# A change to a kernel

A Trainium2 kernel in raw Bass. Each change is traced through the code before it is run; then its result is given, and at the end why.

## The inputs

From the reference program:

~~~python
kernel_name = 'mk_adaln_d1_jaxref_r8_9651f8'
~~~

The reference program's inputs, by name, type and shape:

~~~text
L0_attn_x: float32 [16, 256, 128]
L0_attn_Wq: float32 [128, 128]
L0_attn_bq: float32 [128]
L0_attn_Wk: float32 [128, 128]
L0_attn_bk: float32 [128]
L0_attn_Wv: float32 [128, 128]
L0_attn_bv: float32 [128]
L0_attn_Wo: float32 [128, 128]
L0_attn_bo: float32 [128]
L0_attn_W1: float32 [128, 512]
L0_attn_b1: float32 [512]
L0_attn_W2: float32 [512, 128]
L0_attn_b2: float32 [128]
L0_attn_g1: float32 [128]
L0_attn_beta1: float32 [128]
L0_attn_g2: float32 [128]
L0_attn_beta2: float32 [128]
L0_ffn_W_r: float32 [128, 128]
L0_ffn_W_k: float32 [128, 128]
L0_ffn_W_v: float32 [128, 128]
L0_ffn_mu_r: float32 [128]
L0_ffn_mu_k: float32 [128]
L0_c: float32 [16, 128]
L0_wmod: float32 [128, 768]
~~~

## The kernel

This version passes the check below. Parts that the changes do not touch are left out, as marked.

~~~python
from contextlib import ExitStack
import numpy as np
import concourse.bass as bass
from concourse import mybir
F32 = mybir.dt.float32
BF16 = mybir.dt.bfloat16
ALU = mybir.AluOpType
ACT = mybir.ActivationFunctionType
S, L, D = 16, 256, 128
NC = L // 128
H, DH = 16, 8
FF = 4
# ... lines 13 to 17 left out
G1, BETA1, MU, B1, BQ, B2, G2, BETA2, BO, COLS = (S + i for i in (0, 1, 2, 4, 8, 9, 10, 11, 12, 15))
CA, CB, SAMCA, SB, MOVE, KEEP, FIRST, SHIFT, ROW, KINDS = 0, 1, 2, 3, 4, 6, 8, 10, 11, 12
G_ROW, GB_ROW, GATE_ROW = range(3)
R_W, K_W = range(2)
DIRECT = 2
BV_PARTS = ((2, 8), (8, 16))
GM_PARTS = ((0, 2), (2, 6), (6, 11), (11, 16))
LAST = S - 1
def build(nc, a, out, scratch):
    with ExitStack() as ctx:
# ... lines 28 to 31 left out
        banks = [ctx.enter_context(nc.psum_tensor(f"bank{i}", [128, 512], F32)) for i in range(8)]
        kqvo = sb("kqvo", [128, 4, D])
        wk, wq, wv, wo = (kqvo[:, i, :] for i in range(4))
        w12 = sb("w12", [128, 2, FF * 128])
        w1, w2 = w12[:, 0, :], w12[:, 1, :].rearrange("p (f d) -> p f d", f=FF)
        mix_w = sb("mix_w", [128, 3, D])
        wrT, wkT, wvT = (mix_w[:, i, :] for i in range(3))
        cols = sb("cols", [128, COLS])
# ... lines 40 to 45 left out
        ones3 = sb("ones3", [128, 128], BF16)
        bq_col = sb("bq_col", [128, 1])
        b1_cols = sb("b1_cols", [128, FF])
        beta1_b2 = sb("beta1_b2", [128, 1])
        neg1 = sb("neg1", [128, 1])
# ... lines 51 to 57 left out
        raw_mod = sb("raw_mod", [128, 4 * S])
        warm = sb("warm", [128, 128])
        mod_rows = sb("mod_rows", [S, 3, D])
        bv_rows = sb("bv_rows", [S, D])
# ... lines 62 to 66 left out
        bias_parts = sb("bias_parts", [128, D], BF16)
        x_all = sb("x_all", [128, S * NC, D])
        bv_row = sb("bv_row", [128, S, D])
        gm_rows = sb("gm_rows", [128, S, 3, D])
        n1 = [sb(f"n1_{p}", [128, NC, D]) for p in range(2)]
        hT = [sb(f"hT{p}", [128, L]) for p in range(2)]
        exp_k = sb("exp_k", [128, NC, D])
        k_sb = sb("k_sb", [128, NC, D])
        exp_q = sb("exp_q", [128, L])
        relu_q = sb("relu_q", [128, L])
        qT = sb("qT", [128, L])
        a_sb = sb("a_sb", [128, D])
        wv_mod = [sb(f"wv_mod{p}", [128, D]) for p in range(2)]
        wv_plus = [sb(f"wv_plus{p}", [128, D + H]) for p in range(2)]
        mean_r, shift_n1, one_pair = (sb(n, [128, NC]) for n in ("mean_r", "shift_n1", "one_pair"))
# ... lines 82 to 86 left out
        ny = sb("ny", [128, NC, D])
        x1T = sb("x1T", [128, L])
        hid = sb("hid", [128, FF, L])
# ... lines 90 to 109 left out
        NORMS = ("n1", "ny", "z", "n3", "end")
# ... lines 111 to 113 left out
        rstd = {n: sb(f"rstd_{n}", [128, NC]) for n in NORMS}
        x_in = [sem(f"x_in{i}") for i in range(4)]
        cols_loaded, kq_loaded = sem("cols_loaded"), sem("kq_loaded")
        wmod_loaded = [sem(f"wmod_loaded{i}") for i in range(2)]
        wvo_loaded, w12_loaded, mix_loaded = map(sem, ("wvo_loaded", "w12_loaded", "mix_loaded"))
# ... lines 119 to 123 left out
        const_pool, const_dve = sem("const_pool"), sem("const_dve")
        tanh_c_ok, silu_ok = sem("tanh_c_ok"), sem("silu_ok")
        warm_ok, gates_turned, rows_ok, raw_ok = map(sem, ("warm_ok", "gates_turned", "rows_ok", "raw_ok"))
        cols_mm, bv_mm, bias_mm, b1_mm = map(sem, ("cols_mm", "bv_mm", "bias_mm", "b1_mm"))
        bq_ok, b1_ok = sem("bq_ok"), sem("b1_ok")
        parts, cols_ok, bv_ok = sem("parts"), sem("cols_ok"), sem("bv_ok")
        gate_ok, shift_cols, pad_ok = sem("gate_ok"), sem("shift_cols"), sem("pad_ok")
        direct_mm, direct_ok = sem("direct_mm"), sem("direct_ok")
# ... lines 132 to 134 left out
        (hT_ok, x1T_ok, expk_ok, expq_ok, attT_ok, hida_ok, hidb_ok, keep_ok, a_ok, tanh_ok, reluk_ok, ksq_ok) = map(
            sem, ("hT_ok x1T_ok expk_ok expq_ok attT_ok hida_ok hidb_ok keep_ok a_ok tanh_ok reluk_ok "
                 "ksq_ok").split())
# ... lines 138 to 148 left out
        mean_ok, shift_n1_ok, xb_ok, wvg_ok, out_ok, wvp_ok = map(sem, "mean_ok shift_n1_ok xb_ok wvg_ok out_ok wvp_ok".split())
# ... lines 150 to 153 left out
        def chunked(bank):
            return bank[:, 0:NC * D].rearrange("p (c d) -> p c d", c=NC)
# ... lines 156 to 158 left out
        def live(s):
            return 0 <= s < S
        def draining(t):
            return t >= S
# ... lines 163 to 168 left out
        def hidden_bank(t):
            return banks[3] if draining(t) else banks[6]
        def need(eng, signal, count, most=S):
            count = min(count, most)
            if count > 0:
                eng.wait_ge(signal, count)
        block = ctx.enter_context(nc.Block())
        @block.sync
        def _(sp):
# ... lines 178 to 187 left out
            def load_bv(i):
                first, end = BV_PARTS[i]
                sp.dma_start(bv_row[:, first:end, :],
                             scratch["bv"][first:end, :].unsqueeze(0).broadcast_to([128, end - first, D])).then_inc(bv_in[i], 16)
            def load_gm(i):
                first, end = GM_PARTS[i]
# ... lines 194 to 217 left out
        def _(act):
            act.dma_start(cols[:, :], a["cols"]).then_inc(cols_loaded, 16)
            act.wait_ge(const_dve, 2)
            nc.scalar.activation(table_load[:, :], neg1[:, :], ACT.Tanh)
            act.dma_start(bias3[:, :], a["bk"].rearrange("(a d) -> a d", a=1).broadcast_to([3, D])).then_inc(bias_loaded, 16)
            act.wait_ge(cols_loaded, 16)
            nc.scalar.activation(tanh_c[:, :], cols[:, 0:S], ACT.Tanh, scale=0.5).then_inc(tanh_c_ok, 1)
            act.wait_ge(pad_ok, 1)
            act.dma_start(bv_pad[0:1, :], a["bv"].rearrange("(a d) -> a d", a=1)).then_inc(bv_loaded, 16)
            def take_n1(s):
                need(act, aks_mm, s - 1)
                need(act, shift_n1_ok, s + 1)
                if s < 5:
                    act.wait_ge(x_in[(0, 1, 2, 2, 3)[s]], 16)
                for c in range(NC):
                    last = nc.scalar.activation(n1[s % 2][:, c, :], x_all[:, NC * s + c, :], ACT.Identity,
                                                scale=rstd["n1"][:, c:c + 1], bias=shift_n1[:, c:c + 1])
# ... lines 235 to 243 stand in the diff
                need(act, attT_mm, s + 1)
                nc.scalar.activation(attT[:, :], banks[0][:, 0:L], ACT.Copy).then_inc(attT_ok, 1)
            def keep_first(s):
                nc.scalar.activation(keepT[:, :, 0:1], modT[:, FIRST:FIRST + 2, s:s + 1], ACT.Copy)
# ... lines 248 to 266 stand in the diff
                    if sc == 0:
                        act.wait_ge(shift_cols, 2)
                    keep_first(sc)
# ... lines 270 to 307 stand in the diff
                    need(act, reluk_ok, sc + 1)
                    nc.scalar.activation(ksqT[:, :], relu_k[:, :], ACT.Square).then_inc(ksq_ok, 1)
                    need(act, prod_ok, sc)
                    need(act, r_mm, sc + 1)
# ... lines 312 to 324 stand in the diff
                act.wait_ge(relu_signal, count)
                nc.scalar.activation(square[:, part], relu[:, part], ACT.Square).then_inc(signal, 1)
            s13, s14 = LAST - 2, LAST - 1
            whole, c0, c1 = slice(0, L), slice(0, 128), slice(128, L)
            act.wait_ge(x1T_mm, S)
            nc.scalar.activation(x1T[:, :], banks[7][:, 0:L], ACT.Identity, scale=cols[:, G1:G1 + 1],
                                 bias=beta1_b2[:, :]).then_inc(x1T_ok, 1)
            def hidden_of_last(f):
                act.wait_ge((w1a_mm, w1b_mm)[f // 2], S + f % 2)
                nc.scalar.activation(hid[:, f, :], banks[(7, 3, 0, 4)[f]][:, 0:L], ACT.Relu,
                                     bias=b1_cols[:, f:f + 1]).then_inc(hid_last, 1)
            def h2_of(s, tile, signal):
                act.wait_ge(h2T_mm, s + 1)
                nc.scalar.activation(tile[:, 1:1 + L], banks[2][:, 0:L], ACT.Identity, scale=mod_col(CB, s),
                                     bias=mod_col(SB, s)).then_inc(signal, 1)
# ... lines 340 to 344 left out
            for c in range(NC):
                last = nc.scalar.activation(n3[:, c, :], x2[s14 % 3][:, c, :], ACT.Identity, scale=rstd["n3"][:, c:c + 1],
                                            bias=shift_n3[:, c:c + 1])
# ... lines 348 to 354 left out
            def h2_of_last(c):
                act.wait_ge(h2T_last[c], 1)
                nc.scalar.activation(h2[1][:, 1 + c * 128:1 + (c + 1) * 128], banks[(7, 3)[c]][:, 0:128], ACT.Identity,
                                     scale=mod_col(CB, LAST), bias=mod_col(SB, LAST)).then_inc(h2_ok[1], 1)
# ... lines 359 to 361 left out
            def tanh_of_last(c):
                act.wait_ge(r_last[c], 1)
                nc.scalar.activation(tanh_last[:, c, :], banks[(4, 1)[c]][:, c * D:(c + 1) * D], ACT.Tanh,
                                     scale=0.5).then_inc(tanh_last_ok[c], 1)
# ... lines 366 to 380 left out
        def _(pool):
# ... lines 382 to 397 left out
            pool.wait_ge(const_dve, 5)
            def norm_scale(name, count):
                need(pool, mv_ok[name], count)
                nc.gpsimd.tensor_tensor(vare[name][:, :], mv[name][:, :, 1], eps[:, :], ALU.add).then_inc(vare_ok[name], 1)
# ... lines 402 to 404 left out
                nc.gpsimd.tensor_tensor(rstd[name][:, :], vare[name][:, :], power[:, :], ALU.pow).then_inc(rstd_ok[name], 1)
            def first_scale(s):
                norm_scale("n1", s + 1)
                need(pool, rstd_ok["n1"], s + 1)
                nc.gpsimd.tensor_tensor(mean_r[:, :], mv["n1"][:, :, 0], rstd["n1"][:, :], ALU.mult).then_inc(mean_ok, 1)
                need(pool, mean_ok, s + 1)
                need(pool, n1_ok, s)
                nc.gpsimd.tensor_tensor(shift_n1[:, :], one_pair[:, :], mean_r[:, :], ALU.subtract).then_inc(shift_n1_ok, 1)
            def plus_row(s):
                need(pool, wvm_ok, s - 1)
                need(pool, kv_mm, s - 1)
                if s == DIRECT:
                    pool.wait_ge(const_pool, 9)
# ... lines 418 to 424 stand in the diff
                pool.wait_ge(gate_ok, 1)
# ... lines 426 to 431 stand in the diff
                pool.wait_ge(cols_loaded, 16)
                nc.gpsimd.tensor_tensor(gate_cols[:, G_ROW:GB_ROW + 1, :], gates[:, 0:1, :].broadcast_to([128, 2, S]),
                                        cols[:, G2:G2 + 2].unsqueeze(2).broadcast_to([128, 2, S]), ALU.mult)
                nc.gpsimd.tensor_scalar(gate_cols[:, GATE_ROW, :], gates[:, 1, :], 0.5, None, ALU.mult).then_inc(gate_ok, 1)
            def gate_weights(s):
                need(pool, v_mm, s - 3)
                pool.wait_ge(gm_in[part_of(GM_PARTS, s)], 16)
                nc.gpsimd.tensor_tensor(gate_tile(s)[:, :], wvT, gm_rows[:, s, GATE_ROW, :], ALU.mult).then_inc(wvg_ok, 1)
            def x_plus_shift(s, tile):
                pool.wait_ge(gm_in[part_of(GM_PARTS, s)], 16)
                nc.gpsimd.tensor_tensor(tile[:, :, :], x_all[:, NC * s:NC * (s + 1), :],
                                        gm_rows[:, s, GB_ROW:GB_ROW + 1, :].broadcast_to([128, NC, D]),
                                        ALU.add).then_inc(xb_ok, 1)
            def take_out(s):
                need(pool, stored[s % 2], 16 * (s // 2), 16 * S)
                need(pool, prod_ok, s + 1)
# ... lines 448 to 453 stand in the diff
                    gate_columns()
                if live(t - 4) and t < S:
                    if sc == 0:
                        pool.wait_ge(mix_loaded, 16)
                    gate_weights(sc)
                if t == MIX_AT:
                    pool.wait_ge(mix_loaded, 16)
                    pool.wait_ge(cols_loaded, 16)
                    nc.gpsimd.tensor_tensor(mix_now[:, :, :], mix_w[:, 0:2, :],
                                            cols[:, MU:MU + 2].unsqueeze(2).broadcast_to([128, 2, D]),
                                            ALU.mult).then_inc(mixw_ok, 1)
# ... lines 465 to 469 left out
                y_first = t == S
# ... lines 471 to 500 left out
            first, second = slice(0, 1), slice(1, 2)
# ... lines 502 to 510 left out
        def _(dve):
# ... lines 512 to 521 left out
            def norm_stats(name, source):
                for c in range(NC):
                    ins = nc.vector.bn_stats(stats[name][:, c, :], source(c))
                ins.then_inc(stats_ok[name], 1)
            def norm_mv(name, count=None):
                if count is not None:
                    dve.wait_ge(const_dve, 1)
                    need(dve, stats_ok[name], count)
                for c in range(NC):
                    ins = nc.vector.bn_aggr(mv[name][:, c, :], stats[name][:, c, :])
                ins.then_inc(mv_ok[name], 1)
# ... lines 533 to 538 left out
            def x_chunk(t):
                return lambda c: x_all[:, NC * t + c, :]
# ... lines 541 to 552 left out
            nc.vector.tensor_tensor(bq_col[:, :], cols[:, BQ:BQ + 1], banks[6][:, 0:1], ALU.subtract).then_inc(bq_ok, 1)
            dve.wait_ge(bias_loaded, 16)
            nc.vector.scalar_tensor_tensor(bias_k[:, :], bias3[:, :], 1.0, banks[6][0:3, D:2 * D], ALU.add,
                                           ALU.subtract).then_inc(parts, 1)
            def bias_part(i):
                source = rest if i else bias_k
                dve.wait_ge(parts, 2 + 2 * i)
                nc.vector.tensor_copy(high[i][:, :], source[:, :]).then_inc(parts, 1)
                dve.wait_ge(parts, 3 + 2 * i)
                dest = bias_parts[0:3, :] if i else rest[:, :]
                nc.vector.scalar_tensor_tensor(dest, high[i][:, :], part_mask[:, i:i + 1], source[:, :], ALU.mult,
                                               ALU.add).then_inc(parts, 1)
            bias_part(0)
            dve.wait_ge(cols_mm, 1)
            nc.vector.tensor_scalar(modT[:, CA, :], banks[1][:, 0:S], 1.0, None, ALU.add).then_inc(cols_ok, 1)
            dve.wait_ge(cols_ok, 1)
            nc.vector.scalar_tensor_tensor(modT[:, SHIFT, :], banks[1][:, S:2 * S], cols[:, BO:BO + 1], modT[:, CA, :], ALU.add,
                                           ALU.subtract)
# ... lines 571 to 584 stand in the diff
                dve.wait_ge(cols_ok, 4)
                for i in range(2):
                    mu = cols[:, MU + i:MU + i + 1]
                    nc.vector.tensor_scalar(modT[:, FIRST + i, :], modT[:, SB, :], mu, None, ALU.mult)
# ... lines 589 to 614 left out
            def step_end(t):
                sd, sc = t - 2, t - 4
# ... lines 617 to 630 left out
            def mix_half(i, s):
                need(dve, (keep_ok, keepk_ok)[i], s + 1)
                nc.vector.scalar_tensor_tensor(mixT[:, i, :], banks[2][:, 0:L], modT[:, MOVE + i, s:s + 1],
                                               keepT[:, i, :], ALU.mult, ALU.add).then_inc((mix_ok, mixk_ok)[i], 1)
            def step(t):
                sa, sb_, sd, sp_, sc = t, t - 1, t - 2, t - 3, t - 4
# ... lines 637 to 641 left out
                def q_elu():
                    need(dve, expq_ok, sa + 1)
                    nc.vector.scalar_tensor_tensor(qT[:, :], exp_q[:, :], 1.0, relu_q[:, :], ALU.min,
                                                   ALU.add).then_inc(q_ok, 1)
                def attention():
                    need(dve, rden_ok, sb_ + 1)
                    for c in range(NC):
                        last = nc.vector.tensor_tensor(att[:, c, :].rearrange("p (h d) -> p h d", h=H),
                                                       u[:, c, 0:D].rearrange("p (h d) -> p h d", h=H),
                                                       rden[:, c, :].unsqueeze(2).broadcast_to([128, H, DH]), ALU.mult)
                    last.then_inc(att_ok, 1)
                y_first = t == S
# ... lines 654 to 668 stand in the diff
                    need(dve, den_ok, sb_ + 1)
                    nc.vector.reciprocal(rden[:, :, :], den[:, :, :]).then_inc(rden_ok, 1)
                if t == S:
                    attention()
                if draining(t):
# ... lines 674 to 677 left out
                if live(t - 1) and not draining(t):
                    attention()
                if live(t):
                    need(dve, expk_ok, sa + 1)
# ... lines 682 to 687 stand in the diff
                        y_stats()
                        norm_mv("ny", sb_ + 1)
                    middle(sp_)
                    if y_first:
# ... lines 692 to 700 stand in the diff
                if live(t - 3):
                    norm_mv("n3", sp_ + 1)
                if t < 3:
                    q_elu()
                if t == 0:
                    direct_weights(1)
# ... lines 707 to 713 stand in the diff
                if live(t - 1) and not y_first and t != 1:
                    norm_mv("ny", sb_ + 1)
                if t == S:
                    gated(sc)
                if live(t - 3) and not y_first:
                    take_n3(t)
                if live(t):
                    if t == 0:
                        dve.wait_ge(const_pool, 9)
# ... lines 723 to 728 stand in the diff
                    dve.wait_ge(b1_mm, 1)
                    nc.vector.tensor_tensor(b1_cols[:, :], cols[:, B1:B1 + FF], banks[6][:, 0:FF], ALU.subtract).then_inc(b1_ok, 1)
            steps(step)
# ... lines 732 to 737 left out
            def vare_of(name, part, count):
                dve.wait_ge(mv_ok[name], count)
                nc.vector.tensor_scalar(vare[name][:, part], mv[name][:, part, 1], EPS_LN, None, ALU.add).then_inc(vare_last, 1)
# ... lines 741 to 807 left out
        def _(pe):
            pe.wait_ge(warm_ok, 1)
            def keep_warm(count):
                for _ in range(count):
                    nc.tensor.matmul(banks[7][:, 0:128], warm[:, :], warm[:, :], start=True, stop=True)
            keep_warm(WARM)
            def modulation_columns(bank, chunks, first=0):
                for i, chunk in enumerate(chunks, first):
                    last = nc.tensor.matmul(bank[:, i * S:(i + 1) * S], wmod[:, chunk * D:(chunk + 1) * D], siluT[:, :],
                                            start=True, stop=True)
                return last
            pe.wait_ge(kq_loaded, 16)
            pe.wait_ge(cols_loaded, 16)
            nc.tensor.matmul(banks[6][:, 0:1], wq, cols[:, BO:BO + 1], start=True, stop=True)
            nc.tensor.matmul(banks[6][0:3, D:2 * D], cols[:, BO:BO + 3], wk, start=True, stop=True).then_inc(bias_mm, 1)
            keep_warm(1)
            pe.wait_ge(silu_ok, 2)
# ... lines 825 to 850 stand in the diff
            def direct_row(s):
                pe.wait_ge(cols_ok, 3)
                pe.wait_ge(wvo_loaded, 16)
                pe.wait_ge(bv_loaded, 16)
                dest = banks[2][:, s * D:(s + 1) * D]
                nc.tensor.matmul(dest, modT[:, ROW, s:s + 1].broadcast_to([128, 128]), wv, start=True, stop=False)
                nc.tensor.matmul(dest, part128[:, :], bv_pad[:, :], start=False, stop=True).then_inc(direct_mm, 1)
            def transpose_in(bank, tile, signal):
                for c in range(NC):
                    last = nc.tensor.transpose(bank[:, c * 128:(c + 1) * 128], tile[:, c, :], ident[:, :])
                last.then_inc(signal, 1)
            def residual_into(bank, tileT, c):
                return nc.tensor.matmul(bank[:, c * D:(c + 1) * D], tileT[:, c * 128:(c + 1) * 128], ident[:, :],
                                        start=(c == 0), stop=False, is_transpose=True)
            def feed_forward_out(f0, f1):
                for f in range(f0, f1):
                    for c in range(NC):
                        last = nc.tensor.matmul(banks[6][:, c * D:(c + 1) * D], hid[:, f, c * 128:(c + 1) * 128], w2[:, f, :],
                                                start=False, stop=(f == FF - 1 and c == NC - 1))
                return last
# ... lines 871 to 875 left out
            def attention_transposes(s):
                need(pe, att_ok, s + 1)
                need(pe, hT_ok, s + 2)
                need(pe, reluk_ok, s - 3)
                transpose_in(banks[0], att, attT_mm)
            def output_product(s):
                need(pe, attT_ok, s + 1)
                need(pe, ny_ok, s)
                if s == 0:
                    pe.wait_ge(raw_ok, 1)
                for c in range(NC):
                    residual_into(banks[1], hT[s % 2], c)
                    last = nc.tensor.matmul(banks[1][:, c * D:(c + 1) * D], attT[:, c * 128:(c + 1) * 128], wo,
                                            start=False, stop=(c == NC - 1))
                last.then_inc(y_mm, 1)
            def attention_product(s):
                if live(s):
                    need(pe, kvs_ok, s + 1)
                    need(pe, q_ok, s + 1)
                    if s == LAST:
                        need(pe, ny_ok, s)
                    for c in range(NC):
                        last = nc.tensor.matmul(attention_bank(s)[:, c * (D + H):(c + 1) * (D + H)],
                                                qT[:, c * 128:(c + 1) * 128], kvs[:, :], start=True, stop=True)
                    last.then_inc(u_mm, 1)
            def mix_products(t):
                sc = t - 4
                if live(t - 4):
# ... lines 904 to 907 left out
                    nc.tensor.matmul(banks[0][:, 0:L], wkT, mixT[:, 1, :], start=True, stop=True).then_inc(kk_mm, 1)
                    need(pe, mix_ok, sc + 1)
                    need(pe, k_ok, sc + 5)
                    for c in range(NC):
# ... lines 912 to 940 stand in the diff
                    n3_transposes(t)
# ... lines 942 to 1018 stand in the diff
                    need(pe, q_ok, sc + 5)
                    need(pe, prod_ok, sc)
                    for c in range(NC):
# ... lines 1022 to 1036 stand in the diff
                return slice(c * 128, (c + 1) * 128)
            def hidden_of_last(f):
                return nc.tensor.matmul(banks[(7, 3, 0, 4)[f]][:, 0:L], w1[:, f * 128:(f + 1) * 128], x1T[:, :],
                                        start=True, stop=True)
            pe.wait_ge(x1T_ok, S)
            hidden_of_last(0).then_inc(w1a_mm, 1)
            pe.wait_ge(hidb_ok, LAST)
            hidden_of_last(1).then_inc(w1a_mm, 1)
            pe.wait_ge(reluk_ok, s13)
            hidden_of_last(2).then_inc(w1b_mm, 1)
            pe.wait_ge(tanh_ok, s13)
            hidden_of_last(3).then_inc(w1b_mm, 1)
            pe.wait_ge(z1_ok, LAST)
# ... lines 1050 to 1159 left out
~~~

## The check

Each version is built for the chip and then run in the instruction-level simulator with its race detector on. The run must end, and the outputs must be finite and agree with the reference within bounds. A version can fail by a data race, a semaphore race, a deadlock, NaN or inf, wrong values, a read of memory that it has not written, or a refusal by the build. The simulator fills memory that was never written with NaN and refuses most reads of bytes that still belong to an earlier tile. The race detector takes semaphore waits and drains, with what follows from them, as order. Queue order serves between TensorE's matmuls and transposes, except in the row-tile case below; on another engine it does not order a compute instruction's write after an earlier compute instruction's read, whatever the distance. It also counts as data races, when nothing orders them, two engines on one PSUM bank and 32-partition quadrant, reads included; two matmuls from different row tiles of one tiling mode into one bank and quadrant; and two Pool instructions in which different Q7 cores both read or both write the same 16 partitions, the cores being counted from each operand's start partition. A wait on an engine's compute instruction covers its earlier compute instructions. Most reads of SBUF or PSUM bytes last written under another tensor's name are refused, padding included.

## Change 1, to the kernel above

~~~diff
--- before.py
+++ after.py
@@ -235,9 +235,10 @@
                 last.then_inc(n1_ok, 1)
             take_n1(0)
             act.wait_ge(cols_ok, 2)
-            def raw_columns():
-                act.wait_ge(cols_mm, 2)
-                nc.scalar.activation(raw_mod[:, :], banks[1][:, 0:4 * S], ACT.Copy).then_inc(raw_ok, 1)
+            def raw_columns(i):
+                act.wait_ge(cols_mm, 2 + i)
+                part = slice((2 - 2 * i) * S, (4 - 2 * i) * S)
+                nc.scalar.activation(raw_mod[:, part], banks[1][:, part], ACT.Copy).then_inc(raw_ok, 1)
             def mod_col(kind, s):
                 return modT[:, kind, s:s + 1]
             def attention_turned(s):
@@ -248,19 +249,81 @@
             def keep(i, s):
                 nc.scalar.activation(keepT[:, i, 1:L], banks[2][:, 0:L - 1], ACT.Identity, scale=mod_col(KEEP + i, s),
                                      bias=mod_col(SB, s)).then_inc((keep_ok, keepk_ok)[i], 1)
+            def h_turned(s):
+                need(act, y_mm, s - 1)
+                need(act, hT_mm, s + 1)
+                nc.scalar.activation(hT[s % 2][:, :], banks[0][:, 0:L], ACT.Identity, scale=mod_col(CA, s),
+                                     bias=mod_col(SHIFT, s)).then_inc(hT_ok, 1)
+            def x1_turned(s):
+                need(act, x1T_mm, s + 1)
+                nc.scalar.activation(x1T[:, :], banks[7][:, 0:L], ACT.Identity, scale=cols[:, G1:G1 + 1],
+                                     bias=beta1_b2[:, :]).then_inc(x1T_ok, 1)
+            def k_exponent(s):
+                need(act, k_mm, s + 1)
+                nc.scalar.activation(exp_k[:, :, :], chunked(banks[4]), ACT.Exp, bias=neg1[:, :]).then_inc(expk_ok, 1)
+            def q_exponent(s):
+                need(act, q_ok, s)
+                need(act, q_mm, s + 1)
+                nc.scalar.activation(exp_q[:, :], banks[5][:, 0:L], ACT.Exp, bias=bq_col[:, :])
+            def q_relu():
+                nc.scalar.activation(relu_q[:, :], banks[5][:, 0:L], ACT.Relu, bias=bq_col[:, :]).then_inc(expq_ok, 1)
+            def hidden_out(s, f):
+                if f % 2 == 0:
+                    need(act, (w1a_mm, w1b_mm)[f // 2], s + 1)
+                bank = hidden_bank(s + 2) if f >= 2 else banks[7]
+                last = nc.scalar.activation(hid[:, f, :], bank[:, f % 2 * L:(f % 2 + 1) * L], ACT.Relu, bias=b1_cols[:, f:f + 1])
+                if f % 2:
+                    last.then_inc((hida_ok, hidb_ok)[f // 2], 1)
+            def state_out(s):
+                need(act, aks_mm, s + 1)
+                nc.scalar.activation(a_sb[:, :], banks[3][:, 0:D], ACT.Copy).then_inc(a_ok, 1)
+            def weights_of(s):
+                act.wait_ge(wvo_loaded, 16)
+                need(act, wvp_ok, s - 1 - DIRECT)
+                nc.scalar.activation(wv_mod[s % 2][:, :], wv, ACT.Copy, scale=mod_col(CA, s)).then_inc(wvm_ok, 1)
+            def first_steps():
+                h_turned(0)
+                k_exponent(0)
+                act.wait_ge(bq_ok, 1)
+                q_exponent(0)
+                q_relu()
+                state_out(0)
+                h_turned(1)
+                raw_columns(0)
+                act.wait_ge(bv_mm, 1)
+                nc.scalar.activation(bv_rows[:, :], banks[6][0:S, 2 * D:3 * D], ACT.Copy).then_inc(bv_ok, 1)
+                k_exponent(1)
+                q_exponent(1)
+                raw_columns(1)
+                q_relu()
+                attention_turned(0)
+                state_out(1)
+                take_n1(2)
+                weights_of(2)
+                act.wait_ge(gates_turned, 1)
+                nc.scalar.activation(mod_rows[:, :, :], banks[2][0:S, D:4 * D].rearrange("p (k d) -> p k d", k=3),
+                                     ACT.Copy).then_inc(rows_ok, 1)
+                h_turned(2)
+                k_exponent(2)
+                q_exponent(2)
+                x1_turned(0)
+                q_relu()
+                attention_turned(1)
+                state_out(2)
+                act.wait_ge(b1_ok, 1)
+                for f in range(FF):
+                    hidden_out(0, f)
+                take_n1(3)
+                weights_of(3)
             def step(t):
                 sa, sb_, sd, sc = t, t - 1, t - 2, t - 4
+                if t < 3:
+                    if t == 0:
+                        first_steps()
+                    return
                 if live(t):
-                    need(act, y_mm, sa - 1)
-                    need(act, hT_mm, sa + 1)
-                    nc.scalar.activation(hT[t % 2][:, :], banks[0][:, 0:L], ACT.Identity, scale=mod_col(CA, sa),
-                                         bias=mod_col(SHIFT, sa)).then_inc(hT_ok, 1)
-                if t == 1:
-                    raw_columns()
-                if live(t - 2):
-                    need(act, x1T_mm, sd + 1)
-                    nc.scalar.activation(x1T[:, :], banks[7][:, 0:L], ACT.Identity, scale=cols[:, G1:G1 + 1],
-                                         bias=beta1_b2[:, :]).then_inc(x1T_ok, 1)
+                    h_turned(sa)
+                x1_turned(sd)
                 if live(t - 4):
                     need(act, mix_ok, sc)
                     need(act, h2T_mm, sc + 1)
@@ -270,38 +333,17 @@
                     keep(R_W, sc)
                     keep(K_W, sc)
                 if live(t):
-                    need(act, k_mm, sa + 1)
-                    nc.scalar.activation(exp_k[:, :, :], chunked(banks[4]), ACT.Exp, bias=neg1[:, :]).then_inc(expk_ok, 1)
-                    if t == 0:
-                        act.wait_ge(bq_ok, 1)
-                    if t == 1:
-                        attention_turned(0)
-                    need(act, q_ok, sa)
-                    need(act, q_mm, sa + 1)
-                    nc.scalar.activation(exp_q[:, :], banks[5][:, 0:L], ACT.Exp, bias=bq_col[:, :])
-                    nc.scalar.activation(relu_q[:, :], banks[5][:, 0:L], ACT.Relu, bias=bq_col[:, :]).then_inc(expq_ok, 1)
-                if live(t - 2):
-                    if sd == 0:
-                        act.wait_ge(b1_ok, 1)
-                    need(act, w1a_mm, sd + 1)
-                    nc.scalar.activation(hid[:, 0, :], banks[7][:, 0:L], ACT.Relu, bias=b1_cols[:, 0:1])
-                if live(t - 1) and t != 1:
-                    attention_turned(sb_)
-                if live(t - 2):
-                    nc.scalar.activation(hid[:, 1, :], banks[7][:, L:2 * L], ACT.Relu, bias=b1_cols[:, 1:2]).then_inc(hida_ok, 1)
-                if live(t - 2):
-                    need(act, w1b_mm, sd + 1)
-                    for f in range(2, FF):
-                        last = nc.scalar.activation(hid[:, f, :], hidden_bank(t)[:, (f - 2) * L:(f - 1) * L], ACT.Relu,
-                                                    bias=b1_cols[:, f:f + 1])
-                    last.then_inc(hidb_ok, 1)
+                    k_exponent(sa)
+                    q_exponent(sa)
+                    q_relu()
+                hidden_out(sd, 0)
+                attention_turned(sb_)
+                for f in range(1, FF):
+                    hidden_out(sd, f)
                 if live(t):
-                    need(act, aks_mm, sa + 1)
-                    nc.scalar.activation(a_sb[:, :], banks[3][:, 0:D], ACT.Copy).then_inc(a_ok, 1)
-                if DIRECT <= t + 1 < S:
-                    act.wait_ge(wvo_loaded, 16)
-                    need(act, wvp_ok, sa - DIRECT)
-                    nc.scalar.activation(wv_mod[(t + 1) % 2][:, :], wv, ACT.Copy, scale=mod_col(CA, sa + 1)).then_inc(wvm_ok, 1)
+                    state_out(sa)
+                if live(t + 1):
+                    weights_of(t + 1)
                 if live(t - 4):
                     need(act, kk_mm, sc + 1)
                     nc.scalar.activation(relu_k[:, :], banks[0][:, 0:L], ACT.Relu).then_inc(reluk_ok, 1)
@@ -312,13 +354,6 @@
                     nc.scalar.activation(tanh_r[:, :, :], chunked(banks[4]), ACT.Tanh, scale=0.5).then_inc(tanh_ok, 1)
                 if live(t + 1):
                     take_n1(t + 1)
-                if t == 1:
-                    act.wait_ge(gates_turned, 1)
-                    nc.scalar.activation(mod_rows[:, :, :], banks[2][0:S, D:4 * D].rearrange("p (k d) -> p k d", k=3),
-                                         ACT.Copy).then_inc(rows_ok, 1)
-                if t == 0:
-                    act.wait_ge(bv_mm, 1)
-                    nc.scalar.activation(bv_rows[:, :], banks[6][0:S, 2 * D:3 * D], ACT.Copy).then_inc(bv_ok, 1)
             steps(step)
             def squared_relu(bank, relu, square, part, relu_signal, signal, count):
                 nc.scalar.activation(relu[:, part], bank[:, part], ACT.Relu).then_inc(relu_signal, 1)
@@ -418,7 +453,7 @@
                 pool.wait_ge(bv_in[part_of(BV_PARTS, s)], 16)
                 nc.gpsimd.tensor_tensor(wv_plus[s % 2][:, 0:D], wv_mod[s % 2][:, :], bv_row[:, s, :], ALU.add).then_inc(wvp_ok, 1)
             first_scale(0)
-            def gate_columns():
+            def gate_parts():
                 raw = raw_mod[:, 2 * S:4 * S].rearrange("p (k s) -> p k s", k=2)
                 pool.wait_ge(raw_ok, 1)
                 nc.gpsimd.tensor_scalar(gate_sign[:, :, :], raw, 0.0, 0.5, ALU.is_ge, ALU.subtract).then_inc(gate_ok, 1)
@@ -426,6 +461,7 @@
                 nc.gpsimd.tensor_tensor(gate_size[:, :, :], gate_sign[:, :, :], raw, ALU.mult).then_inc(gate_ok, 1)
                 pool.wait_ge(gate_ok, 2)
                 nc.gpsimd.tensor_scalar(gate_pos[:, :, :], gate_size[:, :, :], 0.125, 4.0, ALU.max, ALU.mult).then_inc(gate_ok, 1)
+            def gate_columns():
                 pool.wait_ge(gate_ok, 3)
                 nc.gpsimd.tensor_tensor(gates[:, :, :], gate_sign[:, :, :], gate_pos[:, :, :], ALU.mult).then_inc(gate_ok, 1)
                 pool.wait_ge(gate_ok, 4)
@@ -448,6 +484,8 @@
                 nc.gpsimd.tensor_tensor(out_sb[s % 2][:, :, :], x2[s % 3][:, :, :], prod[:, :, :], ALU.add).then_inc(out_ok, 1)
             def step(t):
                 sa, sb_, sd, sp_, sc = t, t - 1, t - 2, t - 3, t - 4
+                if t == 1:
+                    gate_parts()
                 if live(t + 1):
                     first_scale(sa + 1)
                 if t == 1:
@@ -571,14 +609,22 @@
             nc.vector.tensor_tensor(modT[:, SAMCA, :], banks[1][:, S:2 * S], modT[:, CA, :], ALU.subtract).then_inc(cols_ok, 1)
             dve.wait_ge(cols_ok, 2)
             nc.vector.tensor_scalar(modT[:, ROW, :], modT[:, SAMCA, :], 1.0 / 128, None, ALU.mult).then_inc(cols_ok, 1)
+            dve.wait_ge(x_in[1], 16)
+            norm_stats("n1", x_chunk(1))
+            norm_mv("n1", 2)
             bias_part(1)
+            def second_n1(c):
+                if c == 0:
+                    dve.wait_ge(shift_n1_ok, 2)
+                return nc.vector.tensor_scalar(n1[1][:, c, :], x_all[:, NC + c, :], rstd["n1"][:, c:c + 1],
+                                               shift_n1[:, c:c + 1], ALU.mult, ALU.add)
             def direct_weights(s):
                 dve.wait_ge(direct_mm, DIRECT)
                 dve.wait_ge(wvo_loaded, 16)
                 nc.vector.scalar_tensor_tensor(wv_plus[s][:, 0:D], wv, modT[:, CA, s:s + 1], banks[2][:, s * D:(s + 1) * D],
                                                ALU.mult, ALU.add).then_inc(direct_ok, 1)
             def second_columns():
-                dve.wait_ge(raw_ok, 1)
+                dve.wait_ge(raw_ok, 2)
                 nc.vector.tensor_scalar(modT[:, CB, :], raw_mod[:, 0:S], 1.0, None, ALU.add)
                 nc.vector.tensor_copy(modT[:, SB, :], raw_mod[:, S:2 * S]).then_inc(cols_ok, 1)
             def shift_columns():
@@ -654,15 +700,20 @@
                 def y_stats():
                     need(dve, y_mm, sb_ + 1)
                     norm_stats("ny", lambda c: y[:, c, :])
-                if live(t + 1):
-                    if t in (0, 1, 3):
+                if t == 0:
+                    second_n1(0)
+                if live(t + 1) and t:
+                    if t in (1, 3):
                         dve.wait_ge(x_in[(1, 2, 2, 3)[t]], 16)
                     norm_stats("n1", x_chunk(t + 1))
                     need(dve, stats_ok["n1"], sa + 2)
+                    if t == 1:
+                        need(dve, mean_ok, sa + 1)
+                        norm_mv("n1")
                 if live(t - 1):
                     need(dve, u_mm, sb_ + 1)
                     nc.vector.tensor_scalar(den[:, :, :], u[:, :, D:D + H], EPS_ATTN, None, ALU.add).then_inc(den_ok, 1)
-                if live(t + 1):
+                if live(t + 1) and t > 1:
                     need(dve, mean_ok, sa + 1)
                     norm_mv("n1")
                 if live(t - 1):
@@ -682,6 +733,7 @@
                     nc.vector.scalar_tensor_tensor(k_sb[:, :, :], exp_k[:, :, :], 1.0, chunked(banks[4]), ALU.min,
                                                    ALU.max).then_inc(k_ok, 1)
                 if t == 0:
+                    second_n1(1).then_inc(n1_ok, 1)
                     direct_weights(0)
                 if live(t - 3):
                     if y_first:
@@ -692,9 +744,6 @@
                         normalise("ny", ny, lambda c: y[:, c, :], sb_ + 1, ny_ok)
                     need(dve, x2_ok, sp_ + 1)
                     norm_stats("n3", lambda c: x2_p[:, c, :])
-                if t == 1:
-                    y_stats()
-                    norm_mv("ny", 1)
                 if live(t - 4) and not draining(t):
                     mix_half(K_W, sc)
                     mix_half(R_W, sc)
@@ -707,7 +756,7 @@
                 if t == 2:
                     second_columns()
                     shift_columns()
-                if live(t - 1) and not y_first and t != 1:
+                if live(t - 1) and not y_first:
                     y_stats()
                 if live(t) and not (t < 3):
                     q_elu()
@@ -723,6 +772,8 @@
                     need(dve, kv_mm, sa + 1)
                     need(dve, u_mm, sa)
                     nc.vector.tensor_tensor(kvs[:, :], banks[3][:, 0:D + H], mask[:, :], ALU.mult).then_inc(kvs_ok, 1)
+                if t == 1:
+                    norm_mv("ny", 1)
                 if live(t - 1) and not y_first:
                     normalise("ny", ny, lambda c: y[:, c, :], sb_ + 1, ny_ok)
                 if t == 1:
@@ -825,26 +876,22 @@
             pe.wait_ge(wmod_loaded[0], 16)
             modulation_columns(banks[1], (1, 0)).then_inc(cols_mm, 1)
             keep_warm(WARM_N1)
-            def second_modulation(part):
+            def second_modulation(chunks, first):
                 pe.wait_ge(wmod_loaded[1], 16)
                 pe.wait_ge(cols_ok, 3)
-                if part == 0:
-                    modulation_columns(banks[1], (4, 3))
-                else:
-                    modulation_columns(banks[1], (2, 5), 2).then_inc(cols_mm, 1)
+                modulation_columns(banks[1], chunks, first).then_inc(cols_mm, 1)
             def turn_gates():
                 pe.wait_ge(gate_ok, 5)
                 pe.wait_ge(direct_ok, DIRECT)
                 for i in range(3):
                     last = nc.tensor.transpose(banks[2][0:S, (1 + i) * D:(2 + i) * D], gate_cols[:, i, :], ident[:, :])
                 last.then_inc(gates_turned, 1)
-            def hidden_bias():
-                pe.wait_ge(w12_loaded, 16)
-                pe.wait_ge(bv_ok, 1)
-                for f in range(FF):
+            def hidden_bias(f0, f1):
+                for f in range(f0, f1):
                     last = nc.tensor.matmul(banks[6][:, f:f + 1], w1[:, f * 128:(f + 1) * 128], cols[:, B2:B2 + 1],
                                             start=True, stop=True)
-                last.then_inc(b1_mm, 1)
+                if f1 == FF:
+                    last.then_inc(b1_mm, 1)
             def bv_product():
                 nc.tensor.matmul(banks[6][0:S, 2 * D:3 * D], modT[:, ROW, :], wv, start=True, stop=False)
                 nc.tensor.matmul(banks[6][0:S, 2 * D:3 * D], part128[:, 0:S], bv_pad[:, :], start=False, stop=True).then_inc(bv_mm, 1)
@@ -912,29 +959,104 @@
                         last = nc.tensor.matmul(banks[4][:, c * D:(c + 1) * D], mixT[:, 0, c * 128:(c + 1) * 128], wrT,
                                                 start=True, stop=True)
                     last.then_inc(r_mm, 1)
+            def k_product(s):
+                need(pe, hT_ok, s + 1)
+                need(pe, k_ok, s)
+                need(pe, tanh_ok, s - 4)
+                nc.tensor.matmul(chunked(banks[4]), ones3[:, :], bias_parts[:, :].unsqueeze(1).broadcast_to([128, NC, D]),
+                                 start=True, stop=False)
+                for c in range(NC):
+                    last = nc.tensor.matmul(banks[4][:, c * D:(c + 1) * D], hT[s % 2][:, c * 128:(c + 1) * 128],
+                                            wk, start=False, stop=(c == NC - 1))
+                last.then_inc(k_mm, 1)
+            def q_product(s):
+                need(pe, q_ok, s)
+                need(pe, prod_ok, s - 4)
+                nc.tensor.matmul(banks[5][:, 0:L], wq, hT[s % 2][:, :], start=True, stop=True).then_inc(q_mm, 1)
+            def state_product(s):
+                need(pe, k_ok, s + 1)
+                need(pe, kvs_ok, s)
+                need(pe, att_ok, s)
+                for c in range(NC):
+                    last = nc.tensor.matmul(banks[3][:, 0:D], n1[s % 2][:, c, :], k_sb[:, c, :], start=(c == 0),
+                                            stop=(c == NC - 1))
+                last.then_inc(aks_mm, 1)
+            def value_of_state(s):
+                need(pe, a_ok, s + 1)
+                if s < DIRECT:
+                    pe.wait_ge(direct_ok, s + 1)
+                else:
+                    need(pe, wvp_ok, s - 1)
+                nc.tensor.matmul(banks[3][:, 0:D + H], a_sb[:, :], wv_plus[s % 2][:, :], start=True, stop=True).then_inc(kv_mm, 1)
+            def n1_transposes(s):
+                need(pe, n1_ok, s + 1)
+                need(pe, attT_ok, s - 1)
+                need(pe, reluk_ok, s - 4)
+                transpose_in(banks[0], n1[s % 2], hT_mm)
+            def ny_transposes(s):
+                need(pe, ny_ok, s + 1)
+                need(pe, hida_ok, s)
+                transpose_in(banks[7], ny, x1T_mm)
+            def hidden_product(s, f):
+                bank = hidden_bank(s + 2) if f >= 2 else banks[7]
+                return nc.tensor.matmul(bank[:, f % 2 * L:(f % 2 + 1) * L], w1[:, f * 128:(f + 1) * 128], x1T[:, :],
+                                        start=True, stop=True)
+            def first_steps():
+                pe.wait_ge(const_pool, 4)
+                n1_transposes(0)
+                direct_row(0)
+                direct_row(1)
+                pe.wait_ge(parts, 6)
+                pe.wait_ge(const_dve, 7)
+                k_product(0)
+                q_product(0)
+                bv_product()
+                state_product(0)
+                n1_transposes(1)
+                second_modulation((2, 5), 2)
+                value_of_state(0)
+                k_product(1)
+                attention_product(0)
+                q_product(1)
+                second_modulation((4, 3), 0)
+                pe.wait_ge(w12_loaded, 16)
+                pe.wait_ge(bv_ok, 1)
+                hidden_bias(0, 2)
+                attention_transposes(0)
+                state_product(1)
+                output_product(0)
+                value_of_state(1)
+                turn_gates()
+                n1_transposes(2)
+                attention_product(1)
+                hidden_bias(2, FF)
+                k_product(2)
+                q_product(2)
+                attention_transposes(1)
+                ny_transposes(0)
+                state_product(2)
+                need(pe, x1T_ok, 1)
+                hidden_product(0, 0)
+                hidden_product(0, 1).then_inc(w1a_mm, 1)
+                pe.wait_ge(b1_ok, 1)
+                hidden_product(0, 2)
+                hidden_product(0, 3).then_inc(w1b_mm, 1)
+                output_product(1)
+                value_of_state(2)
+                need(pe, hidb_ok, 1)
+                for c in range(NC):
+                    residual_into(banks[6], x1T, c)
+                feed_forward_out(0, FF).then_inc(z_mm, 1)
             def step(t):
                 sa, sb_, sd, sc = t, t - 1, t - 2, t - 4
-                def hidden_product(f):
-                    bank = hidden_bank(t) if f >= 2 else banks[7]
-                    return nc.tensor.matmul(bank[:, f % 2 * L:(f % 2 + 1) * L], w1[:, f * 128:(f + 1) * 128], x1T[:, :],
-                                            start=True, stop=True)
+                if t < 3:
+                    if t == 0:
+                        first_steps()
+                    return
                 if live(t):
-                    need(pe, n1_ok, sa + 1)
-                    need(pe, attT_ok, sa - 1)
-                    need(pe, reluk_ok, sa - 4)
-                    if t == 0:
-                        pe.wait_ge(const_pool, 4)
-                    transpose_in(banks[0], n1[t % 2], hT_mm)
+                    n1_transposes(sa)
                     attention_product(sb_)
-                    if t == 0:
-                        direct_row(0)
-                        direct_row(1)
-                        pe.wait_ge(parts, 6)
-                        pe.wait_ge(const_dve, 7)
-                if live(t - 2):
-                    need(pe, ny_ok, sd + 1)
-                    need(pe, hida_ok, sd)
-                    transpose_in(banks[7], ny, x1T_mm)
+                ny_transposes(sd)
                 if live(t - 4):
                     if sc == 0:
                         pe.wait_ge(rows_ok, 1)
@@ -942,77 +1064,33 @@
                 if draining(t):
                     attention_product(sb_)
                 if live(t):
-                    need(pe, hT_ok, sa + 1)
-                    need(pe, k_ok, sa)
-                    need(pe, tanh_ok, sa - 4)
-                    nc.tensor.matmul(chunked(banks[4]), ones3[:, :], bias_parts[:, :].unsqueeze(1).broadcast_to([128, NC, D]),
-                                     start=True, stop=False)
-                    for c in range(NC):
-                        last = nc.tensor.matmul(banks[4][:, c * D:(c + 1) * D], hT[t % 2][:, c * 128:(c + 1) * 128],
-                                                wk, start=False, stop=(c == NC - 1))
-                    last.then_inc(k_mm, 1)
-                    if t == 1:
-                        attention_transposes(0)
-                    need(pe, q_ok, sa)
-                    need(pe, prod_ok, sa - 4)
-                    nc.tensor.matmul(banks[5][:, 0:L], wq, hT[t % 2][:, :], start=True, stop=True).then_inc(q_mm, 1)
-                    if t == 0:
-                        bv_product()
-                    if t == 1:
-                        output_product(0)
-                if live(t - 2):
-                    need(pe, x1T_ok, sd + 1)
-                    hidden_product(0)
-                    hidden_product(1).then_inc(w1a_mm, 1)
-                    if sd == 0:
-                        pe.wait_ge(b1_ok, 1)
-                    if draining(t):
-                        need(pe, kvs_ok, S)
-                        need(pe, hidb_ok, sd)
-                    else:
-                        need(pe, z1_ok, sd)
-                    hidden_product(2)
-                if live(t - 1) and t != 1:
-                    attention_transposes(sb_)
-                if live(t - 2):
-                    hidden_product(3).then_inc(w1b_mm, 1)
+                    k_product(sa)
+                    q_product(sa)
+                need(pe, x1T_ok, sd + 1)
+                hidden_product(sd, 0)
+                hidden_product(sd, 1).then_inc(w1a_mm, 1)
+                if draining(t):
+                    need(pe, kvs_ok, S)
+                    need(pe, hidb_ok, sd)
+                else:
+                    need(pe, z1_ok, sd)
+                hidden_product(sd, 2)
+                attention_transposes(sb_)
+                hidden_product(sd, 3).then_inc(w1b_mm, 1)
                 if live(t):
-                    need(pe, k_ok, sa + 1)
-                    need(pe, kvs_ok, sa)
-                    need(pe, att_ok, sa)
-                    for c in range(NC):
-                        last = nc.tensor.matmul(banks[3][:, 0:D], n1[t % 2][:, c, :], k_sb[:, c, :], start=(c == 0),
-                                                stop=(c == NC - 1))
-                    last.then_inc(aks_mm, 1)
-                    if t == 0:
-                        second_modulation(0)
-                    if t == 1:
-                        hidden_bias()
-                if live(t - 1) and t != 1:
-                    output_product(sb_)
+                    state_product(sa)
+                output_product(sb_)
                 mix_products(t)
-                if live(t - 2):
-                    if draining(t):
-                        need(pe, z1_ok, sd)
-                        need(pe, hida_ok, sd + 1)
-                    else:
-                        need(pe, hidb_ok, sd + 1)
-                    for c in range(NC):
-                        residual_into(banks[6], x1T, c)
+                if draining(t):
+                    need(pe, z1_ok, sd)
+                    need(pe, hida_ok, sd + 1)
+                else:
+                    need(pe, hidb_ok, sd + 1)
+                for c in range(NC):
+                    residual_into(banks[6], x1T, c)
                 if live(t):
-                    need(pe, a_ok, sa + 1)
-                    if t < DIRECT:
-                        pe.wait_ge(direct_ok, t + 1)
-                    else:
-                        need(pe, wvp_ok, sa - 1)
-                    nc.tensor.matmul(banks[3][:, 0:D + H], a_sb[:, :], wv_plus[t % 2][:, :], start=True, stop=True).then_inc(kv_mm, 1)
-                if t == 0:
-                    second_modulation(1)
-                    keep_warm(1)
-                if t == 1:
-                    turn_gates()
-                if live(t - 2):
-                    feed_forward_out(0, 2)
+                    value_of_state(sa)
+                feed_forward_out(0, 2)
                 if live(t - 4):
                     need(pe, ksq_ok, sc + 1)
                     need(pe, wvg_ok, sc + 1)
@@ -1022,15 +1100,14 @@
                         last = nc.tensor.matmul(banks[5][:, c * D:(c + 1) * D], ksqT[:, c * 128:(c + 1) * 128], gate_tile(sc)[:, :],
                                                 start=True, stop=True)
                     last.then_inc(v_mm, 1)
-                if live(t - 2):
-                    if draining(t):
-                        need(pe, hidb_ok, sd + 1)
-                        feed_forward_out(2, 3)
-                        pe.wait_ge(ny_ok, S)
-                        transpose_in(banks[7], ny, x1T_mm)
-                        feed_forward_out(3, FF).then_inc(z_mm, 1)
-                    else:
-                        feed_forward_out(2, FF).then_inc(z_mm, 1)
+                if draining(t):
+                    need(pe, hidb_ok, sd + 1)
+                    feed_forward_out(2, 3)
+                    pe.wait_ge(ny_ok, S)
+                    transpose_in(banks[7], ny, x1T_mm)
+                    feed_forward_out(3, FF).then_inc(z_mm, 1)
+                else:
+                    feed_forward_out(2, FF).then_inc(z_mm, 1)
             steps(step)
             s13, s14 = LAST - 2, LAST - 1
             def tokens(c):
~~~

### Trace

**Step 1. The diff by hunk.**
- ACT, `raw_columns(i)`: one copy of bank 1 columns 0:64 becomes two copies. i=0 takes columns 32:64 after `cols_mm` 2, and i=1 takes 0:32 after `cols_mm` 3. Each increments `raw_ok`.
- ACT, `first_steps()`: steps 0 to 2 are written out by hand, later steps call helpers, and `take_n1(1)` is gone.
- Pool: `gate_columns` is split, and `gate_parts` runs at t=1 before `first_scale(2)`.
- DVE prologue: stats and aggregate of x chunk 1 are added before `bias_part(1)`. `second_n1` writes `n1[1]` in step 0. `second_columns` waits for `raw_ok` 2. The places of `norm_mv("n1")` and of step 1's ny work move.
- PE: `second_modulation(chunks, first)` increments `cols_mm` on each call. `hidden_bias` is split. Steps 0 to 2 become `first_steps()`, and the branches for later steps lose their `live(t - 2)` and `live(t - 1)` tests.

**Step 2. raw_mod slices and counts.** With S=16, `part` for i=0 is slice(32, 64), and for i=1 slice(0, 32). PE calls `second_modulation((2, 5), 2)` first. Enumerating from 2, it writes bank 1 columns 32:48 and 48:64, and `cols_mm` becomes 2. Later `second_modulation((4, 3), 0)` writes 0:16 and 16:32, and `cols_mm` becomes 3. Pool's `gate_parts` reads `raw_mod[:, 2 * S:4 * S]` after `raw_ok` 1, which is the first copy. DVE reads 0:32 after `raw_ok` 2. The values and counts agree.

**Step 3. Can PE write bank 1 while ACT reads it?** Both halves lie in the one bank, on all 128 partitions. The old form wrote all four chunks before `cols_mm` 2, and ACT read after that. Now PE's order is: columns 32:64 with `cols_mm` 2, `value_of_state(0)`, `k_product(1)`, `attention_product(0)`, `q_product(1)`, then columns 0:32. ACT's read of 32:64 is released at `cols_mm` 2. The question is what makes PE's second write wait for that read.

The call itself waits for `wmod_loaded[1]` 16 and `cols_ok` 3. Neither comes from this ACT copy. The waits between the two calls are:
- `value_of_state(0)`: `a_ok` 1 and `direct_ok` 1.
- `k_product(1)`: `hT_ok` 2 and `k_ok` 1.
- `attention_product(0)`: `kvs_ok` 1 and `q_ok` 1.
- `q_product(1)`: `q_ok` 1.

ACT's order is `state_out(0)` (`a_ok` 1), `h_turned(1)` (`hT_ok` 2), `raw_columns(0)`, bv_rows, `k_exponent(1)`. The latest ACT instruction that PE has waited for directly is `h_turned(1)`, the one just before the read. A wait covers earlier instructions, not the following one.

**Step 4. Is there an indirect path through DVE or Pool?** `k_ok` 1 and `q_ok` 1 follow `expk_ok` 1 and `expq_ok` 1, both earlier on ACT. `kvs_ok` 1 follows DVE's waits for `const_pool` 9 and `kv_mm` 1. `kv_mm` 1 is PE's own `value_of_state(0)`. `direct_ok` 1 follows `direct_mm` and `wvo_loaded`. A path needs a wait for `raw_ok`, or for a later ACT signal such as `bv_ok`. The printed `raw_ok` waits are `gate_parts` at Pool's t=1, `second_columns` at DVE's t=2, and `if s == 0: pe.wait_ge(raw_ok, 1)` in `output_product(0)`. PE's own wait and its `bv_ok` 1 both come after `second_modulation((4, 3), 0)`. Some DVE and Pool lines are left out, but no printed line supplies the edge.

So ACT's read of bank 1 and PE's write to bank 1 are unordered in the same four quadrants. The Trainium skill's PSUM page says that two engines on one bank and quadrant collide even at disjoint columns, and that a guard must go by bank. The check counts this as a data race. Finding.

**Step 5. Bank 1 afterwards.** `raw_columns(1)` reads 0:32 after `cols_mm` 3. The next writer is `output_product(0)`, whose `attT_ok` 1 comes from `attention_turned(0)`, after `raw_columns(1)` on ACT. That later use closes.

**Step 6. The early aggregate.** Does `norm_mv("n1", 2)` overwrite `mv["n1"]` while Pool still reads it for sequence 0? Pool's `first_scale(0)` reads column 1 for vare and column 0 for `mean_r`, then raises `mean_ok` to 1. The old step 0 had `need(dve, mean_ok, sa + 1)` before its aggregate. The new prologue call waits only for `const_dve` 1 and `stats_ok["n1"]` 2. The printed waits above it are `x_in[1]`, `cols_ok` 2, `cols_mm` 1, `parts` and `bias_loaded`; none follows Pool's reads in the printed text. Lines 541 to 552 are left out, so a wait there cannot be excluded. As printed, this is a second unordered pair, a Pool read against a DVE write.

**Step 7. stats and n1 counts.** `bn_stats` of chunk 1 rewrites `stats["n1"]` after the earlier `bn_aggr` read it. DVE's own wait for `cols_ok` 2 covers that older instruction. Can `n1_ok` be met by different increments? The first is ACT's n1(0). DVE's comes after `shift_n1_ok` 2, for which Pool needs `n1_ok` 1. ACT's n1(2) needs `shift_n1_ok` 3, for which Pool needs `n1_ok` 2. The three are in one chain, so no semaphore race arises.

**Step 8. second_n1 operands.** It reads `rstd["n1"]` and `shift_n1` as per-partition scalars, all in SBUF and fp32, which is legal on VectorE. The rewrite of rstd for sequence 2 follows `mv_ok["n1"]` 3, raised by DVE's t=1 aggregate, after `second_n1(1)` in its queue. That closes.

**Step 9. Deadlock.** PE's `n1_transposes(1)` needs `n1_ok` 2. DVE gets there after `k_ok` 1, whose product PE has already issued. `value_of_state(0)` needs `a_ok` 1, which ACT gives before `raw_columns(0)`. `turn_gates` needs `gate_ok` 5; Pool reaches it after `first_scale(2)`, fed by DVE's early t=1 aggregate. DVE's `y_stats` at t=1 needs `y_mm` 1, and PE issues `output_product(0)` before `value_of_state(1)`, which DVE's kvs(1) needs. No cycle appears.

**Step 10. Bank 6.** `hidden_bias(0, 2)` follows `bv_ok` 1, so ACT's bv read is done. DVE reads after `b1_mm`, raised only at f1 == FF. PE waits for `b1_ok` 1 before the residual writes there. It closes.

**Step 11. Weighing.** First comes the bank 1 pair: ACT's `raw_columns(0)` against PE's `second_modulation((4, 3), 0)`, whose waits are all printed and stop one ACT instruction short. The `mv["n1"]` overwrite is a second fault of the same class, and possibly met earlier. Both are missing orders, so the forecast is a data race.

Verdict before the run: it fails with a data race (chance of passing: 5 in 100).

### Result

The version failed with a data race.

~~~text
RaceCondition: Single-core race (core 0)
WRITE(mv_n1) without proper synchronization with prior op READ(mv_n1) which is Pool instruction #15, but this WRITE is only synchronized with Pool instructions through #9.
Prior Instruction I-783 :  PL TensorTensor wait:S[mv_ok_n1]>=1 out=[dt.float32@vare_n1_set:[[2, 128], [1, 2]]] in=[dt.float32@mv_n1_set+1:[[4, 128], [2, 2]], dt.float32@eps_set:[[2, 128], [1, 2]]] op=AluOpType.add  update:S[vare_ok_n1]++1
Current Instruction I-1388 : DVE BNStatsAggregate wait:S[stats_ok_n1]>=2 out=[dt.float32@mv_n1_set:[[4, 128], [1, 2]]] in=[dt.float32@stats_n1_set:[[12, 128], [1, 6]]] 
~~~

## Trying a fix

Step 6: `mv_n1` is rewritten by the DVE aggregate with wait `stats_ok_n1` >= 2, while Pool instruction #15 reads it. The repair supplies `mean_ok` 1, after both Pool reads. Step 4's unordered bank 1 pair gets `raw_ok` 1 before PE's second write.

~~~diff
--- before.py
+++ after.py
@@ -612,4 +612,5 @@
             dve.wait_ge(x_in[1], 16)
             norm_stats("n1", x_chunk(1))
+            dve.wait_ge(mean_ok, 1)
             norm_mv("n1", 2)
             bias_part(1)
@@ -1019,4 +1020,5 @@
                 attention_product(0)
                 q_product(1)
+                pe.wait_ge(raw_ok, 1)
                 second_modulation((4, 3), 0)
                 pe.wait_ge(w12_loaded, 16)
~~~

`mean_ok` 1 follows both Pool reads, and `first_scale(0)` needs only the first aggregate and constants. `raw_ok` 1 needs `cols_mm` 2, which PE has already issued, so neither wait closes a printed cycle. Both `raw_ok` increments come from ACT in order, so the wait for 1 stays sound. What remains is a Pool wait in left-out lines or a third race in the rewritten first steps; a pass is likely. Chance of passing: 82 in 100.

The patched version passed the check.

The run confirms that the two waits pass the check together; it was not run on a chip. The patch cures the `mv_n1` race and keeps the early aggregate. The `raw_ok` hunk was not tested alone. It keeps PE's second columns from overlapping ACT's first copy, an overlap that the check's bank rule forbids; by the printed code, moving that call below `pe.wait_ge(bv_ok, 1)` would serve too. "needs only the first aggregate and constants" rests partly on left-out lines.

## Why change 1 failed

The deciding rule comes from the check: a read and a later write of the same bytes on two engines are a race when no semaphore wait or drain, nor what follows from them, orders the two. Before the change, `need(dve, mean_ok, sa + 1)` in DVE's step 0 stood before this aggregate.

The Trainium skill's architecture overview says that engines run in parallel and that unsynchronised access to one memory is a real hazard, so a chip could take the wrong statistics.

The trace in hindsight. The forecast was right. Step 6 decided it: "a Pool read against a DVE write" is the reported pair. It rested partly on left-out lines ("a wait there cannot be excluded"); the result settles that nothing there gave the order.

Step 11 put the bank 1 pair first, but allowed that the other was "possibly met earlier", and it was the one reported.

The bank 1 fault of steps 3 and 4 is likely real, but no message shows it. The patched version orders that pair as well, and no run had the first wait without the second.

To carry over. When a producer's call is hoisted into a prologue, list the waits that stood before it in its old place and check that each reader of the shared buffer's previous contents is still waited for, directly or through a chain of waits. A count on the producer's own semaphore, such as `stats_ok["n1"]` here, does not order it after another engine's read.
